# A change to a kernel

A Trainium2 kernel in Tile. Each change is traced through the code before it is run; then its result is given, and at the end why.

## The inputs

From the reference program:

~~~python
kernel_name = 'mk_sandwich_d1_jaxref_r8_a3af0e'
~~~

The reference program's inputs, by name, type and shape:

~~~text
L0_attn_x: float32 [1, 2048, 256]
L0_attn_Wq: float32 [256, 256]
L0_attn_Wk: float32 [256, 256]
L0_attn_Wv: float32 [256, 256]
L0_attn_Wo: float32 [256, 256]
L0_attn_conv_w: float32 [256, 1, 4]
L0_attn_conv_b: float32 [256]
L0_attn_Wig: float32 [256, 256]
L0_attn_big: float32 [256]
L0_attn_Wog: float32 [256, 256]
L0_attn_bog: float32 [256]
L0_attn_Wg: float32 [256, 16]
L0_attn_bg: float32 [16]
L0_attn_vnw: float32 [16]
L0_attn_vnb: float32 [16]
L0_attn_mnw: float32 [16]
L0_attn_mnb: float32 [16]
L0_attn_gnw: float32 [256]
L0_attn_gnb: float32 [256]
L0_attn_ln1w: float32 [256]
L0_attn_ln1b: float32 [256]
L0_attn_ln2w: float32 [256]
L0_attn_ln2b: float32 [256]
L0_attn_Wgate: float32 [256, 1024]
L0_attn_Wval: float32 [256, 1024]
L0_attn_Wout: float32 [1024, 256]
L0_ffn_router_w: float32 [8, 256]
L0_ffn_w_gate: float32 [8, 256, 176]
L0_ffn_w_up: float32 [8, 256, 176]
L0_ffn_w_down: float32 [8, 176, 256]
L0_ffn_sw_gate: float32 [256, 704]
L0_ffn_sw_up: float32 [256, 704]
L0_ffn_sw_down: float32 [704, 256]
L0_ffn_shared_gate_w: float32 [256]
~~~

## The kernel

This version passes the check below. Parts that the changes do not touch are left out, as marked.

~~~python
from contextlib import ExitStack
from itertools import cycle
import concourse.bass as bass
import concourse.tile as tile
from concourse import mybir
from concourse.masks import make_identity, make_upper_triangular
from concourse._compat import with_exitstack
F32 = mybir.dt.float32
U32 = mybir.dt.uint32
I32 = mybir.dt.int32
AF = mybir.ActivationFunctionType
ALU = mybir.AluOpType
# ... lines 13 to 18 stand in the diff
TB = 256
TOPK = 2
@with_exitstack
def kernel_body(ctx: ExitStack, tc: tile.TileContext, a: dict, out: bass.AP):
    nc = tc.nc
    x = a["x"].rearrange("b t c -> (b t) c")
    y_out = out.rearrange("b t c -> (b t) c")
    T, C = x.shape
    H = a["Wg"].shape[1]
    D = C // H
    KC = C // P
    KCONV = a["conv_w"].shape[2]
    HALO = KCONV - 1
    FF = a["Wgate"].shape[1]
    NF = FF // P
    E, _, I = a["w_gate"].shape
    SI = a["sw_gate"].shape[1]
    GU = 2 * I
    WE = KC * GU + 2 * C
    NS = SI // P
    TAIL = SI - NS * P
    NT = TB // P
    NB = T // TB
    NH = NT * H
    NP = NT * TOPK
    assert T % TB == 0 and NT == 2 and KC == 2 and P < I <= 2 * P and TAIL == 64 and E == 8
    ES = T + P
    NR = T * TOPK // P + E - 1
    ROWS = E * ES + E * P
    const = ctx.enter_context(tc.tile_pool(name="const", bufs=1))
    wpool = ctx.enter_context(tc.tile_pool(name="weights", bufs=1))
    act = ctx.enter_context(tc.tile_pool(name="act", bufs=1))
    attention = ExitStack()
    att = attention.enter_context(
        tc.tile_pool(name="attention", bufs=1, side="right", reuse_waits="tile")
    )
    small = ctx.enter_context(tc.tile_pool(name="small", bufs=2))
    ps = ctx.enter_context(tc.tile_pool(name="ps", bufs=2, space=bass.MemoryType.PSUM))
    BANKS = {"A": 2, "B": 1, "M": 3, "S": 1, "D": 1}
    def psum(part):
        return ps.tile([P, 512], F32, tag=part, name=f"ps{part}", bufs=BANKS[part])
    ident = const.tile([P, P], F32, name="ident")
    make_identity(nc, ident)
    ones = const.tile([P, P], F32, name="ones")
    nc.gpsimd.memset(ones, 1.0)
    neg_half = const.tile([P, NT], F32, name="neg_half")
    nc.gpsimd.memset(neg_half, -0.5)
    earlier = const.tile([P, P], F32, name="earlier")
    make_upper_triangular(nc, earlier, diag=False)
    W = C + 2
    zeros = const.tile([P, W], F32, name="zeros")
    nc.gpsimd.memset(zeros, 0.0)
    nc.gpsimd.memset(zeros[:, C : C + 1], float(T * TOPK))
# ... lines 72 to 78 stand in the diff
    experts_iota = count[:, 0:E]
    first_rows = const.tile([P, E], F32, name="first_rows")
    block_rows = const.tile([P, NR], F32, name="block_rows")
    xs = tc.dram_tile([ROWS, W], F32, name="xs")
    ys = tc.dram_tile([T * TOPK, C], F32, name="ys")
    def in_tokens(ap, b):
        return ap[b * TB : (b + 1) * TB, :].rearrange("(n p) c -> p n c", p=P)
    x_tiles = {}
    def load_x(b):
        x_tiles[b] = act.tile([P, NT, C], F32, tag="x", name=f"x_{b}", bufs=NB)
# ... lines 89 to 101 stand in the diff
    nc.scalar.activation(warm, neg_half, AF.Silu)
    w_qk = att.tile([P, KC, 2 * C], F32, name="w_qk")
    nc.sync.dma_start(w_qk[:, :, C:], in_rows(a["Wk"]))
    w_v = att.tile([P, KC, C], F32, name="w_v")
    nc.sync.dma_start(w_v, in_rows(a["Wv"]))
    w_io = att.tile([P, KC, 2 * C], F32, name="w_io")
    nc.sync.dma_start(w_io[:, :, 0:C], in_rows(a["Wig"]))
    load_x(1)
    w_g_raw = const.tile([P, KC, H], F32, name="w_g_raw")
    nc.sync.dma_start(w_g_raw, in_rows(a["Wg"]))
    nc.sync.dma_start(w_qk[:, :, 0:C], in_rows(a["Wq"]))
# ... lines 113 to 127 stand in the diff
    nc.sync.dma_start(w_o, in_rows(a["Wo"]))
    load_x(2)
    w_gate = wpool.tile([P, KC, FF], F32, name="w_gate")
    nc.sync.dma_start(w_gate, in_rows(a["Wgate"]))
    w_val = wpool.tile([P, KC, FF], F32, name="w_val")
    nc.sync.dma_start(w_val, in_rows(a["Wval"]))
    w_out = wpool.tile([P, NF, C], F32, name="w_out")
    nc.sync.dma_start(w_out, in_rows(a["Wout"]))
    for b in range(3, NB):
        load_x(b)
    s_gu = wpool.tile([P, KC, (2 * NS + 1) * P], F32, name="s_gu")
    for c0, c1, src in (
        (0, NS * P, a["sw_gate"][:, 0 : NS * P]),
        (NS * P, 2 * NS * P, a["sw_up"][:, 0 : NS * P]),
        (2 * NS * P, 2 * NS * P + TAIL, a["sw_up"][:, NS * P :]),
        (2 * NS * P + TAIL, (2 * NS + 1) * P, a["sw_gate"][:, NS * P :]),
    ):
        nc.sync.dma_start(s_gu[:, :, c0:c1], in_rows(src))
    s_down = wpool.tile([P, NS + 1, C], F32, name="s_down")
# ... lines 147 to 153 stand in the diff
            n = src.shape[0]
            pt = psum("S")
            for k in range(KC):
                nc.tensor.transpose(
                    pt[:, k * 16 : k * 16 + n], src[:, k * P : (k + 1) * P], ident[:n, :n]
                )
# ... lines 160 to 195 stand in the diff
            y.bitcast(I32), t.bitcast(I32), -0.5, float(0x5F1FFFF9), ALU.mult, ALU.add
        )
        for by, less in ((-0.703952253, 1.68191391), (-0.50000016, 1.50000048)):
            nc.vector.tensor_tensor(w, y, y, ALU.mult)
            nc.vector.scalar_tensor_tensor(w, w, by, t, ALU.mult, ALU.mult)
            nc.vector.scalar_tensor_tensor(y, w, less, y, ALU.add, ALU.mult)
    def stats(part, src):
        nt = src.shape[1]
        st = small.tile([P, nt, 6], F32, tag=f"st{part}", name="ln_st")
        mv = small.tile([P, nt, 2], F32, tag=f"mv{part}", name="ln_mv")
        for n in range(nt):
# ... lines 207 to 215 stand in the diff
        rs = small.tile([P, nt], F32, tag=f"rs{part}", name="ln_rs")
        nc.gpsimd.tensor_scalar(rs, mv[:, :, 1], EPS, None, ALU.add)
        nc.gpsimd.tensor_tensor(rs, rs, neg_half[:, 0:nt], ALU.pow)
        return mv, rs
    def normalize(part, dst, src, mv, rs):
        nt = src.shape[1]
        nb = small.tile([P, nt], F32, tag=f"nb{part}", name="ln_nb")
        nc.vector.scalar_tensor_tensor(nb, mv[:, :, 0], -1.0, rs, ALU.mult, ALU.mult)
        for n in range(nt):
            nc.scalar.activation(
                dst[:, n, :], src[:, n, :], AF.Identity, bias=nb[:, n : n + 1],
                scale=rs[:, n : n + 1],
            )
    def heads(t):
        return t.rearrange("p n (h d) -> p (n h) d", d=D)
    def per_head(s):
        return s.unsqueeze(2).to_broadcast([P, NH, D])
    def over_heads(row):
        return row.unsqueeze(1).to_broadcast([P, NH, D])
    def center(dst, src):
        total = small.tile([P, NH], F32, tag="hn_sum", name="hn_sum")
        nc.vector.tensor_reduce(total, heads(src), AX.X, ALU.add)
# ... lines 238 to 247 stand in the diff
            for n in range(NT):
                nc.tensor.transpose(
                    pt[:, k * TB + n * P : k * TB + (n + 1) * P], src[:, n, k * P : (k + 1) * P],
                    ident,
                )
        return pt.rearrange("p (k t) -> p k t", k=KC)
    def product(po, lhs, rhs):
        for i in range(len(lhs)):
            nc.tensor.matmul(po, lhs[i], rhs[i], start=(i == 0), stop=(i == len(lhs) - 1))
    def tok(n):
        return slice(n * P, (n + 1) * P)
    live = [{} for _ in range(NB)]
    seen = const.tile([P, 2, E], F32, name="seen")
# ... lines 261 to 435 stand in the diff
        rhs = [t["h2T"][:, k, :] for k in range(KC)]
        total = psum("D")
        hids = []
        LAG = 2
        nothing = zeros[:, 0:C].bitcast(mybir.dt.bfloat16)
        nc.tensor.matmul(total, nothing[:, 0:P], nothing, start=True, stop=False)
        def down(f):
            for n in range(NT):
                nc.tensor.matmul(
                    total[:, n * C : (n + 1) * C], hids[f][:, tok(n)], w_out[:, f, :],
                    start=False, stop=(f == NF - 1 and n == NT - 1),
                )
        for f in range(NF):
            po = psum("M")
            product(po[:, 0:TB], [w_gate[:, k, tok(f)] for k in range(KC)], rhs)
            product(po[:, TB:], [w_val[:, k, tok(f)] for k in range(KC)], rhs)
            hid = act.tile([P, TB], F32, tag="hid", name=f"hid_{b}_{f}", bufs=4)
            nc.scalar.activation(hid, po[:, 0:TB], AF.Silu)
            nc.vector.tensor_tensor(hid, hid, po[:, TB:], ALU.mult)
            hids.append(hid)
            if f >= LAG:
                down(f - LAG)
            yield
        for f in range(NF - LAG, NF):
            down(f)
        yield
        nc.vector.tensor_tensor(h1, h1, total.rearrange("p (n c) -> p n c", n=NT), ALU.add)
        mv, rs = scale_of("M", h1)
        yield
        normalize("M", h1, h1, mv, rs)
        nc.gpsimd.tensor_tensor(y, y, h1, ALU.add)
    KEEP_FROM, LATE_FROM, AHEAD = 4, 5, 3
    NG = 2 * NB
    scatters, returns = [], []
    def apart(inst, others):
        for other in others:
            tc.declare_no_dep(inst, other, reason="every pair and every padding has its own rows")
        others.append(inst)
    def after(inst, others):
        for other in others:
            tc.add_manual_dep(
                inst, other.name,
                mybir.DependencyInfo(mybir.DependencyClass.Sync, mybir.DependencyReason.DATA),
                reason="reads rows that it may have written",
            )
    def route(b):
        t = live[b]
        ln = act.tile([P, NT, W], F32, tag="ln3", name=f"ln3_{b}", bufs=2)
        mv, rs = scale_of("R", x_tiles[b])
        yield
        normalize("R", ln[:, :, 0:C], x_tiles[b], mv, rs)
        nc.gpsimd.tensor_copy(ln[:, :, C], first_pair[:, b * NT : (b + 1) * NT])
        yield
        yT = act.tile([P, KC, TB], F32, tag="yT", name=f"yT_{b}", bufs=NB - KEEP_FROM + 1)
        nc.scalar.copy(yT, to_channels("M", ln))
        yield
        po = psum("M")
        for n in range(NT):
            product(
                po[:, n * 16 : n * 16 + E + 1],
                [yT[:, k, tok(n)] for k in range(KC)], [w_r[:, k, :] for k in range(KC)],
            )
        lg = small.tile([P, NT, E + 1], F32, tag="lg", name=f"lg_{b}")
        nc.vector.tensor_copy(
            lg, po[:, 0 : NT * 16].rearrange("p (n e) -> p n e", n=NT)[:, :, 0 : E + 1]
# ... lines 501 to 511 left out
        shape = [P, NP, E]
# ... lines 513 to 530 left out
        at = small.tile([P, NT, TOPK, E], F32, tag="at", name=f"at_{b}")
# ... lines 532 to 538 left out
        rows = small.tile([P, NP], I32, tag="rows", name=f"rows_{b}")
# ... lines 540 to 551 left out
        nc.scalar.activation(th, th, AF.Tanh, scale=0.5)
# ... lines 553 to 556 left out
        t.update(yT=yT, wt=wt)
    part_of = {}
    all_banks = cycle("MAMDBMAS")
    def shared(b, banks=cycle("S")):
# ... lines 561 to 564 left out
        for f in range(NS + 1):
            po = psum(next(banks))
# ... lines 567 to 579 left out
        for n in range(NT):
            pn = psum(next(banks))[:, 0:C]
# ... lines 582 to 585 left out
            gate = t["wt"][:, n, 2:3]
# ... lines 587 to 599 left out
    def tables():
# ... lines 601 to 606 left out
        steps = T // P
        shape = [P, E, steps]
# ... lines 609 to 617 left out
        shape = [P, NR, E]
# ... lines 619 to 623 left out
        of = small.tile([P, NR], F32, tag="of", name="of", bufs=1)
# ... lines 625 to 635 left out
    def number(ap, engine, most):
        return nc.values_load(
            ap, engines=(engine,), min_val=0, max_val=most, skip_runtime_bounds_check_because=why
        )
    def fill(pad_i):
        for e in range(E):
            at = number(pad_i[0:1, e : e + 1], SP, ROWS - P)
            apart(nc.sync.dma_start(xs[bass.ds(at, P), :], zeros).ins, scatters)
    def routed(i, row_i, off_i, of):
        at = number(row_i[0:1, i : i + 1], SP, ROWS - P)
        xb = moe.tile([P, W], F32, tag="xb", name=f"xb_{i}", bufs=4)
        after(nc.sync.dma_start(xb, xs[bass.ds(at, P), :]).ins, scatters)
        pt = psum("A")
# ... lines 649 to 651 left out
        nc.vector.tensor_copy(xT, pt[:, 0 : KC * P].rearrange("p (k t) -> p k t", k=KC))
        pair = small.tile([P, 1], I32, tag="pair", name=f"pair_{i}", bufs=5)
# ... lines 654 to 656 left out
        yield
        off = number(off_i[0:1, i : i + 1], PE, (E - 1) * WE)
        po = psum("M")
        product(
            po[:, 0:GU], [xT[:, k, :] for k in range(KC)],
            [m_w[:, bass.ds(off + k * GU, GU)] for k in range(KC)],
        )
        h = padded[:, i % 2, :]
        nc.scalar.activation(h[:, 0:I], po[:, 0:I], AF.Silu)
        nc.vector.tensor_tensor(h[:, 0:I], h[:, 0:I], po[:, I:GU], ALU.mult)
        yield
        pt = psum("B")
        for k in range(2):
            nc.tensor.transpose(pt[:, tok(k)], h[:, tok(k)], ident)
        hT = moe.tile([P, 2, P], F32, tag="hT", name=f"hT_{i}", bufs=2)
        nc.scalar.copy(hT, pt[:, 0 : 2 * P].rearrange("p (k t) -> p k t", k=2))
        yield
        po = psum("D")
        product(
            po[:, 0:C], [hT[:, 0, :], hT[:, 1, :]],
            [m_w[:, bass.ds(off + KC * GU + k * C, C)] for k in range(2)],
        )
        yb = moe.tile([P, C], F32, tag="yb", name=f"yb_{i}", bufs=2)
        nc.scalar.copy(yb, po[:, 0:C])
# ... lines 681 to 685 left out
    def fetch(b):
        g = [moe.tile([P, NT, C], F32, tag="g", name=f"g{n}_{b}", bufs=NG) for n in range(NT)]
# ... lines 688 to 692 left out
    def combine(b, n, g):
        f_ = part_of[b][:, n, :]
        for j in range(TOPK):
            share = live[b]["wt"][:, n, j : j + 1]
            if b >= LATE_FROM and not j:
                nc.scalar.activation(f_, g[n][:, j, :], AF.Copy, scale=share)
            else:
                nc.vector.scalar_tensor_tensor(f_, g[n][:, j, :], share, f_, ALU.mult, ALU.add)
    def finish(b, halves):
        scales = [(hs, *scale_of("R", part_of[b][:, hs, :])) for hs in halves]
        yield
        for hs, mv, rs in scales:
            f_ = part_of[b][:, hs, :]
            normalize("R", f_, f_, mv, rs)
            nc.vector.tensor_tensor(f_, f_, x_tiles[b][:, hs, :], ALU.add)
            nc.sync.dma_start(in_tokens(y_out, b)[:, hs, :], f_)
    def finish_last(b, n):
        f_ = part_of[b][:, n : n + 1, :]
        mv, rs = scale_of("R", f_)
        nc.vector.tensor_scalar(f_[:, 0, :], f_[:, 0, :], mv[:, 0, 0:1], None, ALU.subtract)
        nc.vector.scalar_tensor_tensor(
            f_[:, 0, :], f_[:, 0, :], rs[:, 0:1], x_tiles[b][:, n, :], ALU.mult, ALU.add
        )
# ... lines 716 to 748 stand in the diff
            closed = True
            attention.close()
            moe = ctx.enter_context(
                tc.tile_pool(name="experts", bufs=1, side="right", reuse_waits="tile")
# ... lines 753 to 756 left out
            for k in range(KC):
                for j, nm in enumerate(("w_gate", "w_up")):
                    c0 = k * GU + j * I
                    nc.sync.dma_start(
                        m_we[:, :, c0 : c0 + I], a[nm][:, k * P : (k + 1) * P, :].rearrange("e p i -> p e i")
                    )
            nc.sync.dma_start(
                m_we[:, :, KC * GU : KC * GU + C], a["w_down"][:, 0:P, :].rearrange("e p h -> p e h")
            )
# ... lines 766 to 772 stand in the diff
        for _ in shared(b, all_banks):
            pass
    padded = moe.tile([P, 2, C], F32, name="padded")
    nc.gpsimd.memset(padded[:, :, I:], 0.0)
    late = {b: shared(b, all_banks) for b in range(LATE_FROM, NB)}
    for _ in range(AHEAD):
        next(late[LATE_FROM])
    blocks = [routed(i, row_i, off_i, of) for i in range(NR)]
    for i in range(NR + 3):
        for lag in range(4):
            if 0 <= i - lag < NR:
                next(blocks[i - lag], None)
    order = (5, 0, 1, 6, 2, 3, 7, 4)
    for b in range(LATE_FROM, NB):
        new_part(b)
    fetched = {b: fetch(b) for b in order}
    jobs = []
    ends = []
    for b in order:
        for n in range(NT):
            jobs.append(lambda b=b, n=n: combine(b, n, fetched[b]))
            if ends:
                jobs.append(ends.pop(0))
        if b < LATE_FROM:
            run = finish(b, [slice(0, NT)])
            ends += [lambda run=run: next(run, None)] * 2
    jobs = iter(jobs + ends)
    def work():
        next(jobs, lambda: None)()
    ends = []
    for b in range(LATE_FROM, NB):
        for step, _ in enumerate(late[b]):
            for run in ends:
                next(run, None)
# ... lines 807 to 809 left out
            if b == NB - 1 and step > NS:
                finish_last(b, step - NS - 1)
        ends.append(finish(b, [slice(0, NT)]))
_ATTN = [
    "x", "Wq", "Wk", "Wv", "Wo", "conv_w", "conv_b", "Wig", "big", "Wog", "bog", "Wg", "bg",
    "vnw", "vnb", "mnw", "mnb", "gnw", "gnb", "ln1w", "ln1b", "ln2w", "ln2b",
# ... lines 816 to 822 left out
def kernel(**inputs):
# ... lines 824 to 828 left out
    for name, short in _INS.items():
        v = _np.ascontiguousarray(inputs[name])
        arrays[f"in_{name}_dram"] = v
        args[short] = nc.dram_tensor(
            f"in_{name}_dram", v.shape, mybir.dt.from_np(v.dtype), kind="ExternalInput"
# ... lines 834 to 839 left out
~~~

## The check

Each version is built for the chip and then run in the instruction-level simulator with its race detector on. The run must end, and the outputs must be finite and agree with the reference within bounds. A version can fail by a data race, a semaphore race, a deadlock, NaN or inf, wrong values, a read of memory that it has not written, or a refusal by the build. The simulator fills memory that was never written with NaN and refuses most reads of bytes that still belong to an earlier tile. Tile gives a tile its slot at its first write; tiles of one tag take their slots in the order in which the code first writes them, while other ready work may be reordered; a deadlock over slots is found when the kernel is built. The race detector takes semaphore waits and drains, with what follows from them, as order. Queue order serves between TensorE's matmuls and transposes, except in the row-tile case below; on another engine it does not order a compute instruction's write after an earlier compute instruction's read, whatever the distance. It also counts as data races, when nothing orders them, two engines on one PSUM bank and 32-partition quadrant, reads included; two matmuls from different row tiles of one tiling mode into one bank and quadrant; and two Pool instructions in which different Q7 cores both read or both write the same 16 partitions, the cores being counted from each operand's start partition. A wait on an engine's compute instruction covers its earlier compute instructions. Most reads of SBUF or PSUM bytes last written under another tensor's name are refused, padding included.

## Change 1, to the kernel above

~~~diff
--- before.py
+++ after.py
@@ -13,6 +13,7 @@
 AX = mybir.AxisListType
 SP, PE = mybir.EngineType.SP, mybir.EngineType.PE
 DVE, POOL = mybir.EngineType.DVE, mybir.EngineType.Pool
+ACT = mybir.EngineType.Activation
 P = 128
 EPS = 1e-5
 L2_EPS = 1e-12
@@ -72,7 +73,6 @@
     first_pair_i = const.tile([P, NB * NT], I32, name="first_pair_i")
     nc.gpsimd.iota(first_pair_i, [[P * TOPK, NB * NT]], base=0, channel_multiplier=TOPK)
     first_pair = const.tile([P, NB * NT], F32, name="first_pair")
-    nc.gpsimd.tensor_copy(first_pair, first_pair_i)
     count_i = const.tile([P, NR], I32, name="count_i")
     nc.gpsimd.iota(count_i, [[1, NR]], base=0, channel_multiplier=0)
     count = const.tile([P, NR], F32, name="count")
@@ -89,13 +89,15 @@
         nc.sync.dma_start(x_tiles[b], in_tokens(x, b))
     def in_rows(ap):
         return ap.rearrange("(k p) n -> p k n", p=P)
-    first, second = ("ln1w", "ln1b", "conv_b"), ("ln2w", "ln2b", "gnw", "gnb", "big", "bog")
-    setup = [act.tile([P, NT, C], F32, tag="h1", name=f"setup{i}", bufs=3) for i in range(2)]
-    first_rows_, second_rows = setup[0][0 : len(first), 0, :], setup[0][0 : len(second), 1, :]
-    bg_row, r_rows = setup[1][0:1, 0, :], setup[1][0 : E + 1, 1, :]
+    first, gate_names = ("ln1w", "ln1b", "conv_b"), ("big", "bog")
+    out_names = ("ln2w", "ln2b", "gnw", "gnb")
+    setup = [act.tile([P, NT, C], F32, tag="h1", name=f"setup{i}", bufs=3) for i in range(3)]
+    in_rows_, gate_rows = setup[0][0 : len(first), 0, :], setup[0][0 : len(gate_names), 1, :]
+    bg_row, out_rows = setup[1][0:1, 0, :], setup[1][0 : len(out_names), 1, :]
+    r_rows = setup[2][0 : E + 1, 0, :]
     load_x(0)
     for r, nm in enumerate(first):
-        nc.scalar.dma_start(first_rows_[r : r + 1, :], a[nm].unsqueeze(0))
+        nc.scalar.dma_start(in_rows_[r : r + 1, :], a[nm].unsqueeze(0))
     conv_w = const.tile([P, KC, KCONV], F32, name="conv_w")
     nc.scalar.dma_start(conv_w, a["conv_w"].rearrange("(k p) o j -> p k (o j)", p=P))
     warm = const.tile([P, NT], F32, name="warm")
@@ -113,15 +115,17 @@
     nc.sync.dma_start(w_io[:, :, C:], in_rows(a["Wog"]))
     bg_raw = const.tile([1, H], F32, name="bg_raw")
     head_rows = {nm: const.tile([P, D], F32, name=nm) for nm in ("vnw", "vnb", "mnw", "mnb")}
-    def load_small():
-        rows = {nm: second_rows[r : r + 1, :] for r, nm in enumerate(second)}
-        for nm in ("big", "bog"):
-            nc.gpsimd.dma_start(rows[nm], a[nm].unsqueeze(0))
+    def load_gate_rows():
+        for r, nm in enumerate(gate_names):
+            nc.gpsimd.dma_start(gate_rows[r : r + 1, :], a[nm].unsqueeze(0))
         nc.gpsimd.dma_start(bg_raw, a["bg"].unsqueeze(0))
-        for nm in second[:-2]:
-            nc.gpsimd.dma_start(rows[nm], a[nm].unsqueeze(0))
-        for nm, tile_ in head_rows.items():
-            nc.gpsimd.dma_start(tile_, a[nm].partition_broadcast(P))
+    def load_rows():
+        for nm in ("vnw", "vnb"):
+            nc.gpsimd.dma_start(head_rows[nm], a[nm].partition_broadcast(P))
+        for r, nm in enumerate(out_names):
+            nc.gpsimd.dma_start(out_rows[r : r + 1, :], a[nm].unsqueeze(0))
+        for nm in ("mnw", "mnb"):
+            nc.gpsimd.dma_start(head_rows[nm], a[nm].partition_broadcast(P))
         nc.gpsimd.dma_start(r_rows[0:E, :], a["router_w"])
         nc.gpsimd.dma_start(r_rows[E : E + 1, :], a["shared_gate_w"].unsqueeze(0))
     w_o = att.tile([P, KC, C], F32, name="w_o")
@@ -147,7 +151,8 @@
     nc.sync.dma_start(s_down[:, 0:NS, :], in_rows(a["sw_down"][0 : NS * P, :]))
     nc.sync.dma_start(s_down[0:TAIL, NS, :], a["sw_down"][NS * P :, :])
     cols_a = const.tile([P, KC, len(first)], F32, name="cols_a")
-    cols_b = const.tile([P, KC, len(second) + 1], F32, name="cols_b")
+    cols_b = const.tile([P, KC, len(gate_names) + 1], F32, name="cols_b")
+    cols_c = const.tile([P, KC, len(out_names)], F32, name="cols_c")
     w_r = const.tile([P, KC, E + 1], F32, name="w_r")
     def to_columns(*groups):
         for src, dst in groups:
@@ -160,36 +165,43 @@
             nc.vector.tensor_copy(
                 dst, pt[:, 0 : KC * 16].rearrange("p (k n) -> p k n", k=KC)[:, :, 0:n]
             )
-    ln1w, ln1b, conv_b = ([cols_a[:, k, r : r + 1] for k in range(KC)] for r in range(len(first)))
-    ln2w, ln2b, gnw, gnb, big_h, bog_h, bg_h = (
-        [cols_b[:, k, r : r + 1] for k in range(KC)] for r in range(len(second) + 1)
+    (ln1w, ln1b, conv_b), (big_h, bog_h, bg_h), (ln2w, ln2b, gnw, gnb) = (
+        [[cols[:, k, r : r + 1] for k in range(KC)] for r in range(cols.shape[2])]
+        for cols in (cols_a, cols_b, cols_c)
     )
     w_g = att.tile([P, KC, C], F32, name="w_g")
     wv_sum = const.tile([P, KC * H], F32, name="wv_sum")
     wv_heads = w_v.rearrange("p k (h d) -> p (k h) d", d=D)
-    def prepare():
+    def center_weights():
         nc.vector.tensor_reduce(wv_sum, wv_heads, AX.X, ALU.add)
         nc.vector.scalar_tensor_tensor(
             wv_heads, wv_sum.unsqueeze(2).to_broadcast([P, KC * H, D]), -1.0 / D, wv_heads,
             ALU.mult, ALU.add,
         )
-        yield
+    def spread_decay():
         nc.vector.tensor_copy(
             w_g.rearrange("p k (h r) -> p k h r", r=D),
             w_g_raw.unsqueeze(3).to_broadcast([P, KC, H, D]),
         )
+    def gate_columns():
         nc.vector.tensor_copy(
             bg_row.rearrange("o (h r) -> o h r", r=D), bg_raw.unsqueeze(2).to_broadcast([1, H, D])
         )
-        last = len(second)
-        to_columns((second_rows, cols_b[:, :, 0:last]), (bg_row, cols_b[:, :, last:]))
-        nc.vector.tensor_scalar(cols_b[:, :, 3:], cols_b[:, :, 3:], 0.5, None, ALU.mult)
-        nc.vector.tensor_scalar(cols_b[:, :, 2:3], cols_b[:, :, 2:3], 2.0, None, ALU.mult)
-        yield
+        to_columns((gate_rows, cols_b[:, :, 0:2]), (bg_row, cols_b[:, :, 2:]))
+        nc.vector.tensor_scalar(cols_b, cols_b, 0.5, None, ALU.mult)
+    def way_out_columns():
+        to_columns((out_rows, cols_c))
+        nc.vector.tensor_scalar(cols_c[:, :, 3:], cols_c[:, :, 3:], 0.5, None, ALU.mult)
+        nc.vector.tensor_scalar(cols_c[:, :, 2:3], cols_c[:, :, 2:3], 2.0, None, ALU.mult)
+    def tables_ready():
         to_columns((r_rows, w_r))
         nc.vector.tensor_copy(count, count_i)
         nc.vector.tensor_scalar(first_rows, experts_iota, float(ES), None, ALU.mult)
         nc.vector.tensor_scalar(block_rows, count, float(P), None, ALU.mult)
+        nc.gpsimd.tensor_copy(first_pair, first_pair_i)
+        nc.gpsimd.memset(seen, 0.0)
+        nc.gpsimd.memset(s_down[TAIL:, NS, :], 0.0)
+        nc.gpsimd.memset(shid[TAIL:, NS, :], 0.0)
     def rsqrt(part, y, t):
         w = small.tile(list(t.shape), F32, tag=f"rw{part}{t.shape[1]}", name="rw")
         nc.vector.tensor_scalar(
@@ -207,9 +219,13 @@
             nc.vector.bn_stats(st[:, n, :], src[:, n, :])
             nc.vector.bn_aggr(mv[:, n, :], st[:, n, :])
         return mv
-    def behind(engine):
-        traced = nc.cur_bb.bb.instructions
-        return tc.issue_after(next(i for i in reversed(traced) if i.engine == engine))
+    def behind(*engines):
+        traced, held = nc.cur_bb.bb.instructions, ExitStack()
+        for engine in engines:
+            last = next((i for i in reversed(traced) if i.engine == engine), None)
+            if last is not None:
+                held.enter_context(tc.issue_after(last))
+        return held
     def scale_of(part, src):
         mv = stats(part, src)
         nt = src.shape[1]
@@ -238,10 +254,12 @@
         nc.vector.scalar_tensor_tensor(
             heads(dst), per_head(total), -1.0 / D, heads(src), ALU.mult, ALU.add
         )
-    def sum_squares(part, dst, t):
+    def squares(part, t):
         sq = att.tile([P, NT, C], F32, tag=f"sq{part}", name="sq", bufs=2)
         nc.scalar.activation(sq, t, AF.Square)
-        nc.vector.tensor_reduce(dst, heads(sq), AX.X, ALU.add)
+        return sq
+    def head_sums(dst, t):
+        nc.vector.tensor_reduce(dst, heads(t), AX.X, ALU.add)
     def to_channels(part, src):
         pt = psum(part)
         for k in range(KC):
@@ -261,175 +279,214 @@
     shid = act.tile([P, NS + 1, TB], F32, name="shid")
     halo, last = [None], [None]
     def enter(b):
-        xt = x_tiles[b]
-        with behind(DVE) if b else ExitStack():
+        t, xt = live[b], x_tiles[b]
+        def enter_stats():
             mv = stats("L", xt)
-        sc = small.tile([P, 2, NT], F32, tag="sc", name=f"sc_{b}")
-        va = small.tile([P, NT], F32, tag="va", name=f"va_{b}")
-        nc.gpsimd.tensor_scalar(va, mv[:, :, 1], 1.0 + EPS, EPS * EPS, ALU.mult, ALU.add)
-        nc.gpsimd.tensor_tensor(sc[:, 1, :], va, neg_half[:, 0:NT], ALU.pow)
-        inner = sc[:, 1, :]
-        nc.gpsimd.tensor_scalar(sc[:, 0, :], mv[:, :, 1], EPS, None, ALU.add)
-        nc.gpsimd.tensor_tensor(sc[:, 0, :], sc[:, 0, :], neg_half, ALU.pow)
-        back = small.tile([P, NT], F32, tag="back", name=f"back_{b}", bufs=5)
-        nc.gpsimd.tensor_tensor(back, va, inner, ALU.mult)
-        nc.gpsimd.tensor_tensor(back, back, sc[:, 0, :], ALU.mult)
-        yield
-        ln = att.tile([P, NT, C], F32, tag="ln1", name=f"ln1_{b}", bufs=5)
-        normalize("L", ln, xt, mv, inner)
-        live[b].update(ln=ln, back=back)
+            inner = small.tile([P, NT], F32, tag="inner", name=f"inner_{b}", bufs=3)
+            va = small.tile([P, NT], F32, tag="va", name=f"va_{b}", bufs=3)
+            nc.gpsimd.tensor_scalar(va, mv[:, :, 1], 1.0 + EPS, EPS * EPS, ALU.mult, ALU.add)
+            nc.gpsimd.tensor_tensor(inner, va, neg_half, ALU.pow)
+            t.update(mv=mv, inner=inner, va=va)
+        def enter_back():
+            mv, inner, va = t["mv"], t["inner"], t["va"]
+            outer = small.tile([P, NT], F32, tag="outer", name=f"outer_{b}")
+            nc.gpsimd.tensor_scalar(outer, mv[:, :, 1], EPS, None, ALU.add)
+            nc.gpsimd.tensor_tensor(outer, outer, neg_half, ALU.pow)
+            back = small.tile([P, NT], F32, tag="back", name=f"back_{b}", bufs=5)
+            nc.gpsimd.tensor_tensor(back, va, inner, ALU.mult)
+            nc.gpsimd.tensor_tensor(back, back, outer, ALU.mult)
+            t.update(back=back)
+        def enter_norm():
+            ln = att.tile([P, NT, C], F32, tag="ln1", name=f"ln1_{b}", bufs=5)
+            normalize("L", ln, xt, t["mv"], t["inner"])
+            t.update(ln=ln)
+        return enter_stats, enter_back, enter_norm
     def project(b):
-        ln = live[b]["ln"]
-        hT = att.tile([P, KC, HALO + TB], F32, tag="hT", name=f"hT_{b}", bufs=3)
-        if halo[0] is None:
-            nc.gpsimd.memset(hT[:, :, 0:HALO], 0.0)
-        else:
-            nc.gpsimd.tensor_copy(hT[:, :, 0:HALO], halo[0][:, :, TB : TB + HALO])
+        t = live[b]
         banks = cycle("AMAM" if b < 3 else "A")
-        pt = to_channels(next(banks), ln)
-        for k in range(KC):
-            nc.scalar.activation(
-                hT[:, k, HALO:], pt[:, k, :], AF.Identity, bias=ln1b[k], scale=ln1w[k]
-            )
-        if b == 1:
-            nc.gpsimd.memset(seen, 0.0)
-            nc.gpsimd.memset(s_down[TAIL:, NS, :], 0.0)
-            nc.gpsimd.memset(shid[TAIL:, NS, :], 0.0)
-        halo[0] = hT
-        yield
-        xc = att.tile([P, KC, TB], F32, tag="xc", name=f"xc_{b}", bufs=2)
-        for k in range(KC):
-            nc.scalar.activation(
-                xc[:, k, :], hT[:, k, 0:TB], AF.Identity, bias=conv_b[k], scale=conv_w[:, k, 0:1]
-            )
-            for j in range(1, KCONV):
+        ss = {}
+        def hT():
+            hT_ = att.tile([P, KC, HALO + TB], F32, tag="hT", name=f"hT_{b}", bufs=3)
+            if halo[0] is None:
+                nc.gpsimd.memset(hT_[:, :, 0:HALO], 0.0)
+            else:
+                nc.gpsimd.tensor_copy(hT_[:, :, 0:HALO], halo[0][:, :, TB : TB + HALO])
+            pt = to_channels(next(banks), t["ln"])
+            for k in range(KC):
+                nc.scalar.activation(
+                    hT_[:, k, HALO:], pt[:, k, :], AF.Identity, bias=ln1b[k], scale=ln1w[k]
+                )
+            halo[0] = t["hT"] = hT_
+        def tap0():
+            t["xc"] = att.tile([P, KC, TB], F32, tag="xc", name=f"xc_{b}", bufs=2)
+            for k in range(KC):
+                nc.scalar.activation(
+                    t["xc"][:, k, :], t["hT"][:, k, 0:TB], AF.Identity, bias=conv_b[k],
+                    scale=conv_w[:, k, 0:1],
+                )
+        def tap(k, j):
+            def run():
+                xc = t["xc"][:, k, :]
                 nc.vector.scalar_tensor_tensor(
-                    xc[:, k, :], hT[:, k, j : j + TB], conv_w[:, k, j : j + 1], xc[:, k, :],
-                    ALU.mult, ALU.add,
-                )
-        nc.scalar.activation(xc, xc, AF.Silu)
-        yield
-        q = att.tile([P, NT, C], F32, tag="q", name=f"q_{b}", bufs=3)
-        k_ = att.tile([P, NT, C], F32, tag="k", name=f"k_{b}", bufs=2)
-        v = att.tile([P, NT, C], F32, tag="v", name=f"v_{b}", bufs=2)
-        lhs = [[hT[:, k, HALO + n * P : HALO + (n + 1) * P] for k in range(KC)] for n in range(NT)]
-        ss = small.tile([P, 3, NH], F32, tag="ss", name=f"ss_{b}")
-        for j, (dst, w) in enumerate(
-            ((k_, w_qk[:, :, C:]), (v, w_v), (q, w_qk[:, :, 0:C]))
-        ):
-            po = psum(next(banks))
-            for n in range(NT):
-                product(po[:, n * C : (n + 1) * C], lhs[n], [w[:, k, :] for k in range(KC)])
-            po = po.rearrange("p (n c) -> p n c", n=NT)
-            nc.scalar.copy(dst, po)
-            sum_squares("A", ss[:, j, :], dst)
-            if j == 1:
-                nc.vector.tensor_scalar(ss[:, 0, :], ss[:, 0, :], 4.0, 4.0 * L2_EPS, ALU.mult, ALU.add)
-                nc.vector.tensor_scalar(ss[:, 1, :], ss[:, 1, :], 1.0 / D, EPS, ALU.mult, ALU.add)
-                rkv = small.tile([P, 2 * NH], F32, tag="rkv", name=f"rkv_{b}")
-                rsqrt("A", rkv, ss[:, 0:2, :].rearrange("p j n -> p (j n)"))
-            yield
-        eq = small.tile([P, NH], F32, tag="eq", name=f"eq_{b}", bufs=3)
-        nc.gpsimd.tensor_scalar(eq, ss[:, 2, :], D * EPS, D * EPS * L2_EPS, ALU.mult, ALU.add)
-        yield
-        nc.vector.tensor_tensor(heads(v), heads(v), per_head(rkv[:, NH:]), ALU.mult)
-        nc.vector.tensor_tensor(heads(v), heads(v), over_heads(head_rows["vnw"]), ALU.mult)
-        nc.vector.tensor_tensor(heads(v), heads(v), over_heads(head_rows["vnb"]), ALU.add)
-        nc.vector.tensor_tensor(heads(k_), heads(k_), per_head(rkv[:, 0:NH]), ALU.mult)
-        yield
-        nc.vector.tensor_tensor(v, v, k_, ALU.mult)
-        yield
-        gates = []
-        for j, (w, bias) in enumerate(((w_io, big_h), (w_io, bog_h), (w_g, bg_h))):
-            t = att.tile([P, KC, TB], F32, tag=f"gate{j}", name=f"gate{j}_{b}", bufs=4 if j == 1 else 2)
-            po = psum(next(banks))
-            for m in range(KC):
-                c0 = (j % 2) * C + m * P
-                product(
-                    po[:, m * TB : (m + 1) * TB], [w[:, k, c0 : c0 + P] for k in range(KC)],
-                    [xc[:, k, :] for k in range(KC)],
-                )
-            for m in range(KC):
-                nc.scalar.activation(
-                    t[:, m, :], po[:, m * TB : (m + 1) * TB], AF.Tanh, bias=bias[m], scale=0.5
-                )
-            gates.append(t)
-            yield
-        ti, to, gamma = gates
-        nc.gpsimd.tensor_scalar(gamma, gamma, 0.5, 0.5, ALU.mult, ALU.add)
-        live[b].update(v=v, ti=ti, to=to, gamma=gamma, q=q, eq=eq)
+                    xc, t["hT"][:, k, j : j + TB], conv_w[:, k, j : j + 1], xc, ALU.mult, ALU.add
+                )
+            run.__name__ = f"tap{j}{k}"
+            return run
+        def silu():
+            nc.scalar.activation(t["xc"], t["xc"], AF.Silu)
+        def values(name, w, bufs):
+            def run():
+                dst = att.tile([P, NT, C], F32, tag=name, name=f"{name}_{b}", bufs=bufs)
+                po = psum(next(banks))
+                for n in range(NT):
+                    c0 = HALO + n * P
+                    product(
+                        po[:, n * C : (n + 1) * C], [t["hT"][:, k, c0 : c0 + P] for k in range(KC)],
+                        [w[:, k, :] for k in range(KC)],
+                    )
+                nc.scalar.copy(dst, po.rearrange("p (n c) -> p n c", n=NT))
+                t[name], t["sq" + name] = dst, squares("A", dst)
+            run.__name__ = name
+            return run
+        def ksum():
+            ss["kv"] = small.tile([P, 2, NH], F32, tag="ss", name=f"ss_{b}")
+            head_sums(ss["kv"][:, 0, :], t["sqk"])
+            nc.vector.tensor_scalar(
+                ss["kv"][:, 0, :], ss["kv"][:, 0, :], 4.0, 4.0 * L2_EPS, ALU.mult, ALU.add
+            )
+        def vsum():
+            head_sums(ss["kv"][:, 1, :], t["sqv"])
+            nc.vector.tensor_scalar(
+                ss["kv"][:, 1, :], ss["kv"][:, 1, :], 1.0 / D, EPS, ALU.mult, ALU.add
+            )
+            t["rkv"] = small.tile([P, 2 * NH], F32, tag="rkv", name=f"rkv_{b}")
+            rsqrt("A", t["rkv"], ss["kv"].rearrange("p j n -> p (j n)"))
+        def qsum():
+            sq = small.tile([P, NH], F32, tag="ssq", name=f"ssq_{b}")
+            head_sums(sq, t["sqq"])
+            t["eq"] = small.tile([P, NH], F32, tag="eq", name=f"eq_{b}", bufs=3)
+            nc.gpsimd.tensor_scalar(t["eq"], sq, D * EPS, D * EPS * L2_EPS, ALU.mult, ALU.add)
+        def vscale():
+            v, k_ = t["v"], t["k"]
+            nc.vector.tensor_tensor(heads(v), heads(v), per_head(t["rkv"][:, NH:]), ALU.mult)
+            nc.vector.tensor_tensor(heads(v), heads(v), over_heads(head_rows["vnw"]), ALU.mult)
+            nc.vector.tensor_tensor(heads(v), heads(v), over_heads(head_rows["vnb"]), ALU.add)
+            nc.vector.tensor_tensor(heads(k_), heads(k_), per_head(t["rkv"][:, 0:NH]), ALU.mult)
+        def vk():
+            nc.vector.tensor_tensor(t["v"], t["v"], t["k"], ALU.mult)
+        def gate(name, w, off, bias, bufs):
+            def run():
+                g = att.tile([P, KC, TB], F32, tag=name, name=f"{name}_{b}", bufs=bufs)
+                po = psum(next(banks))
+                for m in range(KC):
+                    c0 = off + m * P
+                    product(
+                        po[:, m * TB : (m + 1) * TB], [w[:, k, c0 : c0 + P] for k in range(KC)],
+                        [t["xc"][:, k, :] for k in range(KC)],
+                    )
+                for m in range(KC):
+                    nc.scalar.activation(
+                        g[:, m, :], po[:, m * TB : (m + 1) * TB], AF.Tanh, bias=bias[m], scale=0.5
+                    )
+                if name == "decay":
+                    nc.gpsimd.tensor_scalar(g, g, 0.5, 0.5, ALU.mult, ALU.add)
+                t[name] = g
+            run.__name__ = name
+            return run
+        return (
+            hT, tap0, *(tap(k, j) for k in range(KC) for j in range(1, KCONV)), silu,
+            values("k", w_qk[:, :, C:], 2), ksum, values("v", w_v, 2), vsum,
+            values("q", w_qk[:, :, 0:C], 3), qsum, vscale, vk,
+            gate("gate_in", w_io, 0, big_h, 2), gate("decay", w_g, 0, bg_h, 2),
+            gate("gate_out", w_io, C, bog_h, 4),
+        )
     def remember(b):
         t = live[b]
-        u = t["ti"]
         bank = "S" if b < NB - 1 else "A"
-        nc.vector.scalar_tensor_tensor(u, u, 1.0, to_channels(bank, t["v"]), ALU.add, ALU.mult)
-        mem = att.tile([P, KC, TB], F32, tag="mem", name=f"mem_{b}", bufs=2)
-        for k in range(KC):
-            nc.vector.tensor_tensor_scan(
-                mem[:, k, :], t["gamma"][:, k, :], u[:, k, :],
-                0.0 if last[0] is None else last[0][:, k, TB - 1 : TB], ALU.mult, ALU.add,
-            )
-        last[0] = mem
-        yield
-        pt = psum(bank)
-        for n in range(NT):
+        sm = small.tile([P, NH], F32, tag="sm", name=f"sm_{b}", bufs=2)
+        rm = small.tile([P, NH], F32, tag="rm", name=f"rm_{b}", bufs=2)
+        def scan():
+            u = t["gate_in"]
+            nc.vector.scalar_tensor_tensor(
+                u, u, 1.0, to_channels(bank, t["v"]), ALU.add, ALU.mult
+            )
+            mem = att.tile([P, KC, TB], F32, tag="mem", name=f"mem_{b}", bufs=2)
             for k in range(KC):
-                nc.tensor.transpose(
-                    pt[:, n * C + k * P : n * C + (k + 1) * P], mem[:, k, tok(n)], ident
-                )
-        o = att.tile([P, NT, C], F32, tag="o", name=f"o_{b}", bufs=2)
-        center(o, pt.rearrange("p (n c) -> p n c", n=NT))
-        sm = small.tile([P, NH], F32, tag="sm", name=f"sm_{b}")
-        rm = small.tile([P, NH], F32, tag="rm", name=f"rm_{b}")
-        sum_squares("B", sm, o)
-        nc.vector.tensor_scalar(sm, sm, 1.0 / D, EPS, ALU.mult, ALU.add)
-        rsqrt("B", rm, sm)
-        yield
-        nc.vector.tensor_tensor(heads(o), heads(o), per_head(rm), ALU.mult)
-        nc.vector.tensor_tensor(heads(o), heads(o), over_heads(head_rows["mnw"]), ALU.mult)
-        nc.vector.tensor_tensor(heads(o), heads(o), over_heads(head_rows["mnb"]), ALU.add)
-        yield
-        nc.vector.tensor_tensor(o, o, t["q"], ALU.mult)
-        center(o, o)
-        s2 = small.tile([P, NH], F32, tag="sm", name=f"s2_{b}")
-        r2 = small.tile([P, NH], F32, tag="rm", name=f"r2_{b}")
-        sum_squares("B", s2, o)
-        nc.vector.tensor_tensor(s2, s2, t["eq"], ALU.add)
-        rsqrt("B", r2, s2)
-        nc.vector.tensor_tensor(heads(o), heads(o), per_head(r2), ALU.mult)
-        t.update(o=o)
+                nc.vector.tensor_tensor_scan(
+                    mem[:, k, :], t["decay"][:, k, :], u[:, k, :],
+                    0.0 if last[0] is None else last[0][:, k, TB - 1 : TB], ALU.mult, ALU.add,
+                )
+            last[0] = t["mem"] = mem
+        def memT():
+            pt = psum(bank)
+            for n in range(NT):
+                for k in range(KC):
+                    nc.tensor.transpose(
+                        pt[:, n * C + k * P : n * C + (k + 1) * P], t["mem"][:, k, tok(n)], ident
+                    )
+            t["o"] = att.tile([P, NT, C], F32, tag="o", name=f"o_{b}", bufs=2)
+            center(t["o"], pt.rearrange("p (n c) -> p n c", n=NT))
+            t["sqo"] = squares("B", t["o"])
+        def msum():
+            head_sums(sm, t["sqo"])
+            nc.vector.tensor_scalar(sm, sm, 1.0 / D, EPS, ALU.mult, ALU.add)
+            rsqrt("B", rm, sm)
+        def oscale():
+            o = t["o"]
+            nc.vector.tensor_tensor(heads(o), heads(o), per_head(rm), ALU.mult)
+            nc.vector.tensor_tensor(heads(o), heads(o), over_heads(head_rows["mnw"]), ALU.mult)
+            nc.vector.tensor_tensor(heads(o), heads(o), over_heads(head_rows["mnb"]), ALU.add)
+        def oq():
+            nc.vector.tensor_tensor(t["o"], t["o"], t["q"], ALU.mult)
+            center(t["o"], t["o"])
+            t["sqo"] = squares("B", t["o"])
+        def osum():
+            head_sums(sm, t["sqo"])
+            nc.vector.tensor_tensor(sm, sm, t["eq"], ALU.add)
+            rsqrt("B", rm, sm)
+        def onorm():
+            nc.vector.tensor_tensor(heads(t["o"]), heads(t["o"]), per_head(rm), ALU.mult)
+        return scan, memT, msum, oscale, oq, osum, onorm
     def leave(b):
         t = live[b]
-        o = t["o"]
-        pt = to_channels("B", o)
-        oT = att.tile([P, KC, TB], F32, tag="oT", name=f"oT_{b}", bufs=2)
-        for k in range(KC):
-            nc.scalar.activation(oT[:, k, :], pt[:, k, :], AF.Identity, bias=gnb[k], scale=gnw[k])
-        nc.vector.scalar_tensor_tensor(oT, t["to"], 1.0, oT, ALU.add, ALU.mult)
-        yield
-        po = psum("B")
-        h1 = act.tile([P, NT, C], F32, tag="h1", name=f"h1_{b}", bufs=3)
-        for n in range(NT):
-            pn = po[:, n * C : (n + 1) * C]
-            product(pn, [oT[:, k, tok(n)] for k in range(KC)], [w_o[:, k, :] for k in range(KC)])
-        for n in range(NT):
-            pn = po[:, n * C : (n + 1) * C]
-            nc.vector.scalar_tensor_tensor(
-                h1[:, n, :], t["ln"][:, n, :], t["back"][:, n : n + 1], pn, ALU.mult, ALU.add
-            )
-        yield
-        ln = att.tile([P, NT, C], F32, tag="ln2", name=f"ln2_{b}", bufs=2)
-        mv, rs = scale_of("B", h1)
-        yield
-        normalize("B", ln, h1, mv, rs)
-        yield
-        h2T = act.tile([P, KC, TB], F32, tag="h2T", name=f"h2T_{b}", bufs=2)
-        pt = to_channels("B", ln)
-        for k in range(KC):
-            nc.scalar.activation(
-                h2T[:, k, :], pt[:, k, :], AF.Identity, bias=ln2b[k], scale=ln2w[k]
-            )
-        t.update(h1=h1, h2T=h2T)
+        def oT():
+            pt = to_channels("B", t["o"])
+            oT_ = att.tile([P, KC, TB], F32, tag="oT", name=f"oT_{b}", bufs=2)
+            for k in range(KC):
+                nc.scalar.activation(
+                    oT_[:, k, :], pt[:, k, :], AF.Identity, bias=gnb[k], scale=gnw[k]
+                )
+            nc.vector.scalar_tensor_tensor(oT_, t["gate_out"], 1.0, oT_, ALU.add, ALU.mult)
+            t["oT"] = oT_
+        def h1():
+            po = psum("B")
+            h = act.tile([P, NT, C], F32, tag="h1", name=f"h1_{b}", bufs=3)
+            for n in range(NT):
+                product(
+                    po[:, n * C : (n + 1) * C], [t["oT"][:, k, tok(n)] for k in range(KC)],
+                    [w_o[:, k, :] for k in range(KC)],
+                )
+            for n in range(NT):
+                nc.vector.scalar_tensor_tensor(
+                    h[:, n, :], t["ln"][:, n, :], t["back"][:, n : n + 1],
+                    po[:, n * C : (n + 1) * C], ALU.mult, ALU.add,
+                )
+            t["h1"] = h
+        def ln2_stats():
+            t["ln2"] = scale_of("B", t["h1"])
+        def ln2_norm():
+            ln = att.tile([P, NT, C], F32, tag="ln2", name=f"ln2_{b}", bufs=2)
+            normalize("B", ln, t["h1"], *t["ln2"])
+            t["ln2"] = ln
+        def h2T():
+            h2T_ = act.tile([P, KC, TB], F32, tag="h2T", name=f"h2T_{b}", bufs=2)
+            pt = to_channels("B", t["ln2"])
+            for k in range(KC):
+                nc.scalar.activation(
+                    h2T_[:, k, :], pt[:, k, :], AF.Identity, bias=ln2b[k], scale=ln2w[k]
+                )
+            t["h2T"] = h2T_
+        return oT, h1, ln2_stats, ln2_norm, h2T
     def perceptron(b):
         t = live[b]
         y, h1 = x_tiles[b], t["h1"]
@@ -716,33 +773,53 @@
         nc.sync.dma_start(in_tokens(y_out, b)[:, n : n + 1, :], f_)
     def evenly(n):
         return [(s + 0.5) * NF / n for s in range(n)]
-    turns = (
+    places = {
+        "enter_stats": -4.4, "enter_back": -4.3, "enter_norm": -3.4,
+        "hT": 0.2, "tap0": 0.3, "silu": 0.31, "k": 1.2, "ksum": 1.21, "v": 1.4, "vsum": 1.41,
+        "q": 2.2, "qsum": 2.21, "vscale": 3.3, "vk": 4.3, "gate_in": 3.5, "decay": 4.5,
+        "gate_out": 5.5,
+        "scan": 8.5, "memT": 10.1, "msum": 10.11, "oscale": 11.1, "oq": 12.3, "osum": 12.31,
+        "onorm": 12.32,
+        "oT": 16.6, "h1": 18.6, "ln2_stats": 18.8, "ln2_norm": 19.6, "h2T": 21.2,
+    }
+    places.update({f"tap{j}{k}": 0.3 + 0.001 * (k * KCONV + j) for k in range(KC) for j in range(1, KCONV)})
+    runs = (
+        (perceptron, 3, (*range(NF), 7.8, 7.9, 8.6)),
         (route, 4, (1.4, 2.0, 4.2, 5.2, 5.3, 9.2, 10.2, 10.3)),
-        (leave, 2, (0.6, 2.6, 2.8, 3.6, 5.2)),
-        (remember, 1, (0.5, 2.1, 3.1, 4.3)),
-        (project, 0, (0.2, 0.3, 1.2, 1.4, 2.2, 3.1, 3.3, 4.3, 3.5, 4.5, 5.5, 5.5)),
-        (enter, -1, (3.6, 4.6)),
-        (perceptron, 3, (*range(NF), 7.8, 7.9, 8.6)),
         (shared, NB, evenly(NS + 4)),
     )
-    early = {(enter, 1): (0.25, 0.35), (enter, 2): (0.4, 1.3), (remember, 1): (2.5, 4.1, 5.1, 6.1)}
-    early[route, NB - 1] = (1.4, 2.0, 5.6, 6.6, 6.7, 7.9, 7.9, 7.9)
-    steps = []
-    for order, (part, first, places) in enumerate(turns):
-        for b in range(part is enter, KEEP_FROM if part is shared else NB):
+    last_route = (1.4, 2.0, 5.6, 6.6, 6.7, 7.9, 7.9, 7.9)
+    by_name = {}
+    for b in range(NB):
+        for part in (enter, project, remember, leave):
+            for run in part(b):
+                by_name[run.__name__, b] = run
+    for run in (
+        center_weights, spread_decay, gate_columns, way_out_columns, load_gate_rows, load_rows,
+        tables_ready,
+    ):
+        by_name[run.__name__, 0] = run
+    opening = """
+        enter_stats enter_norm center_weights load_gate_rows hT tap0 enter_stats:1
+        tap10 tap20 tap30 tap11 tap21 tap31 k silu v spread_decay ksum enter_norm:1 load_rows q
+        gate_columns gate_in decay enter_stats:2 vsum hT:1 tap0:1 enter_back vscale vk gate_out scan
+        qsum k:1 tap10:1 tap20:1 way_out_columns memT ksum:1 tap30:1 tap11:1 v:1 enter_back:1 msum enter_norm:2
+        oscale oq q:1 hT:2 tap21:1 tap31:1 silu:1 osum onorm vsum:1 k:2 gate_in:1 oT tap0:2 decay:1 enter_back:2
+        h1 gate_out:1 ln2_stats qsum:1 v:2 ln2_norm ksum:2 vscale:1 h2T q:2 vk:1 tables_ready
+    """
+    to_columns((in_rows_, cols_a))
+    for line in opening.split():
+        name, b = line.rsplit(":", 1) if ":" in line else (line, "0")
+        with behind(DVE, POOL, ACT, PE):
+            by_name.pop((name, int(b)))()
+    steps = [(b * NF + places[name], 0, run) for (name, b), run in by_name.items() if name in places]
+    for order, (part, first, at) in enumerate(runs):
+        for b in range(KEEP_FROM if part is shared else NB):
             run = shared(b, cycle("SAA")) if part is shared else part(b)
-            for place in early.get((part, b), places):
-                if b == NB - 1:
-                    place = min(place, 7.9)
-                steps.append(((b + first) * NF + place, order, run))
-    ready = prepare()
-    steps += [(place, -1, ready) for place in (0.0, 0.9, 12.0)]
+            for place in last_route if part is route and b == NB - 1 else at:
+                place = min(place, 7.9) if b == NB - 1 else place
+                steps.append(((b + first) * NF + place, order + 1, lambda run=run: next(run, None)))
     steps.sort(key=lambda s: s[:2])
-    for _ in enter(0):
-        pass
-    to_columns((first_rows_, cols_a))
-    with behind(POOL):
-        load_small()
     closed = False
     for place, _, run in steps:
         if place >= (NB + 2) * NF and not closed:
@@ -766,7 +843,7 @@
             nc.sync.dma_start(
                 m_we[0 : I - P, :, KC * GU + C :], a["w_down"][:, P:, :].rearrange("e p h -> p e h")
             )
-        next(run, None)
+        run()
     pad_i, row_i, off_i, of = tables()
     fill(pad_i)
     for b in range(KEEP_FROM, LATE_FROM):
~~~

### Trace

1. The hunks, in order.
   - `ACT` is added as a name.
   - The early `first_pair` copy is removed.
   - The setup tiles of tag "h1" (`bufs=3`) grow from two to three, and their row slices are renamed.
   - `load_small` splits into `load_gate_rows` and `load_rows`.
   - `cols_b` is split into `cols_b` and `cols_c`.
   - `prepare` becomes five plain functions. `first_pair`, `seen` and the tails of `s_down` and `shid` are now written in `tables_ready`.
   - `behind` takes several engines.
   - `sum_squares` becomes `squares` and `head_sums` (tags "sqA", "sqB", `bufs=2`).
   - `enter`, `project`, `remember` and `leave` return lists of closures. The new small tags are "inner" and "va" (3 each), "outer" (2) and "ssq" (2).
   - The driver runs the text `opening` under `behind(DVE, POOL, ACT, PE)`, then sorts the remaining steps by place.
   - The loop calls `run()`.

2. Setup tiles on tag "h1". Could `h1_0` wait for a setup tile that is read later? `setup[0]` is read by `to_columns((in_rows_, cols_a))` and `gate_columns`, `setup[1]` by `gate_columns` and `way_out_columns`, and `setup[2]` by `tables_ready`. In `opening`, `gate_columns` (third line) precedes `h1` (last line), so slot 0 is free for `h1_0`. `h1_1` is not in `opening`, so it is traced after `tables_ready`. First writes go 0 (scalar DMA), 1 and 2 (both in `load_rows`), in tile order. This closes.

3. Rows read before they are written? `gate_columns` reads `gate_rows` and `bg_raw`, both loaded by `load_gate_rows` on the first line. `way_out_columns` reads `out_rows` from `load_rows` on the second line. `vscale` reads `vnw` and `vnb`, and `oscale` reads `mnw` and `mnb`, from the same load. `r_rows` has all E + 1 rows loaded before `tables_ready`. This closes.

4. Column order and scaling. `cols_b` holds big, bog, bg and the unpacking `(big_h, bog_h, bg_h)` agrees; all three are halved, as before. `cols_c` holds ln2w, ln2b, gnw, gnb. Column 3 (gnb) is multiplied by 0.5 and column 2 (gnw) by 2.0. Earlier, the old `cols_b` had 0.5 on columns 3 onward and 2.0 on column 2, so the constants agree.

5. Moved constants. `first_pair` and `seen` serve `route`, whose first place is 4*NF + 1.4, after `opening`. `s_down` and `shid` tails serve `shared`, which starts at NB*NF. `tables_ready` is the last word of `opening`, so each is written first. The memsets of the two tails start at partition 64 on Pool. This closes.

6. `squares` on tag "sqA", two slots. Order is `k`, `v`, `ksum`, `q`, `vsum`, `qsum`, `k:1`. The tile of `q` takes the slot of `sqk`, read last by `ksum`, which is traced before `q`. The tile of `k:1` takes the slot of `sqv`, read by `vsum`, which is earlier. This closes.

7. "xc" has two slots. `tap0:2` takes the slot of `xc_0`, whose last reader `gate_out` stands two lines earlier. "inner" and "va" have three slots, and blocks 0, 1, 2 fit. This closes.

8. The statistics tile of `enter` on tag "mvL". `stats` says `mv = small.tile([P, nt, 2], F32, tag=f"mv{part}", name="ln_mv")` with no `bufs`, and the pool is `tile_pool(name="small", bufs=2)`. So two slots serve all the "L" statistics, and `enter` is the only caller with "L". Does any reader of an old tile come after the third tile's first write?
   - `enter_stats` 0: `mv_0` takes slot 0. Readers: the Pool `va` at once, `enter_norm` next, and in `enter_back` the Pool instruction `nc.gpsimd.tensor_scalar(outer, mv[:, :, 1], EPS, None, ALU.add)`.
   - `enter_stats:1`: `mv_1` takes slot 1. Readers: its `va`, `enter_norm:1` and `enter_back:1`.
   - `enter_stats:2` (third line): `mv_2` needs slot 0 or slot 1. At that point `enter_back` 0 has not been traced: the line reads `enter_stats:2 vsum hT:1 tap0:1 enter_back`. `enter_back:1` comes on the fourth line.
   The release of a tile depends on all its accessors, so slot 0 is held until the Pool `outer` of block 0 has run, and slot 1 until that of block 1 has.

9. Could the scheduler put `enter_back` 0 ahead of `enter_stats:2`, since its data are ready early? Every word of `opening` is traced inside `with behind(DVE, POOL, ACT, PE):`, and `behind` enters `tc.issue_after(last)` for the latest instruction on each engine. The Pool edges are therefore: `enter_stats:2` traces `va` (which reads `mv_2`) and the `pow` into `inner`. `hT:1` traces the halo copy `nc.gpsimd.tensor_copy(hT_[:, :, 0:HALO], ...)`, queued behind that `pow`. `enter_back` 0 traces `outer`, queued behind the halo copy. The `pow` reads `va_2`, which the first Pool instruction writes. So `outer` of block 0 cannot be placed before the Pool read of `mv_2`.

10. Closing the circle with the concrete instructions:
   - Pool `outer_0` is ordered after the Pool halo copy of `hT:1`, and that after the Pool `va_2` and `pow`.
   - Pool `va_2` reads `mv_2`, so it needs the DVE `bn_aggr` of block 2.
   - That `bn_aggr` is the first write of `mv_2`, so it needs a slot of "mvL".
   - Slot 0 is released only after `outer_0`; slot 1 only after `outer_1`, which is queued behind `outer_0`'s block on Pool.
   No third slot exists. The before version issued `sc[:, 0, :]` and `back` directly after the first `pow` of the same block, so `mv` had only `normalize` left to read it. The split of `enter_back` from `enter_stats` removed that.

11. Other places, briefly. "rkv" and "ss" have two slots: `vsum:1` is the second use, and block 2's `ksum` follows `vsum` of block 0. "sm" and "rm" are now one tile per block, reused in program order for both norms. "o" and "mem" see one block in `opening`. `behind` on the first word finds a latest instruction or skips the engine.

12. Weighing. Data flow, scaling and the setup slots close. The cycle of steps 8 to 10 depends on no timing: two slots, three first writes, and the earliest release queued behind a consumer of the third. A deadlock over slots is found as the kernel is built, so it is met before any race or value can be seen. The forecast is that the build stops on the slot of the third "mvL" tile.

Verdict before the run: it deadlocks (chance of passing: 4 in 100).

### Result

The version deadlocked.

~~~text
DeadlockException: Deadlock detected!
Tile psD_1039 (needed by I-1040, InstMatmult from kernel.py::498) is waiting for a slot of tag 'D' of pool 'ps' (bufs=1); all of that tag's slots are held by psD_743.
Tile ln_mv_318 (needed by I-320, InstBNStatsAggregate from kernel.py::220) is waiting for a slot of tag 'mvL' of pool 'small' (bufs=2); all of that tag's slots are held by ln_mv_196, ln_mv_228.
Tile ln_st_921 (needed by I-923, InstBNStats from kernel.py::219) is waiting for a slot of tag 'stL' of pool 'small' (bufs=2); all of that tag's slots are held by ln_st_317, ln_st_687.
If the tiles on a line above must be live at the same time, raise bufs= for their tag or give some of them another tag.
  line 913, in kernel: with tile.TileContext(nc) as tc:
~~~

## Trying a fix

Steps 8 to 10 found it: ln_mv_196 and ln_mv_228 are blocks 0 and 1, ln_mv_318 is block 2. The ln_st_921 and psD_1039 lines follow from it. The tag needs a third slot, matching the three of "inner" and "va".

~~~diff
--- before.py
+++ after.py
@@ -215,5 +215,7 @@
         nt = src.shape[1]
         st = small.tile([P, nt, 6], F32, tag=f"st{part}", name="ln_st")
-        mv = small.tile([P, nt, 2], F32, tag=f"mv{part}", name="ln_mv")
+        mv = small.tile(
+            [P, nt, 2], F32, tag=f"mv{part}", name="ln_mv", bufs=3 if part == "L" else 2
+        )
         for n in range(nt):
             nc.vector.bn_stats(st[:, n, :], src[:, n, :])
~~~

Blocks 0, 1 and 2 now each have a slot, and `mv_3` is first written after `opening`, when `enter_norm` and `enter_back` of block 0 are already traced. One slot adds 16 bytes per partition before padding. A recount of "k", "v", "q", "sqA", "ss", "hT" and "h1" closes within their slots. The remaining risk is a race or a wrong value that the deadlock hid in the many reordered closures. Chance of passing: 82 in 100.

The patched version passed the check.

The run confirms that a third "mvL" slot removes the cycle, and with it the waits on "stL" and "psD"; no fault showed behind it. It does not show how few slots other tags need, and the patched version was not run on a chip. The patch cures the fault, gives up no part of the change or of its order, and costs one small slot. It is not the only mend that the code allows: with `enter_back` moved ahead of `enter_stats:2` in `opening`, slot 0 would no longer wait on a Pool read queued behind block 2's, at the price of a changed order. That version was not run.

## Why change 1 failed

A tile's slot is released only after all its accessors have run, so when every slot of a tag is held, at least one holder must have no accessor ordered behind an instruction that needs the waiting tile. Here both holders had one. Before the change, `enter` computed `sc[:, 0, :]` right after the first `pow`, so the Pool reads of one block's `mv` were traced before the next block's tile.

On a chip. The build stops while the instructions are being ordered, so no program exists and nothing reaches a chip.

The trace in hindsight. Steps 8 to 10 decided it and hold. The message confirms the tag, `bufs=2` and the waiting `InstBNStatsAggregate`, which agrees with step 9: the scheduler did not move `enter_back` ahead. The pass of the patched version bears out that one more slot was what was missing.

Step 11 is false for one of its two tags: "`vsum:1` is the second use" holds for "rkv", but the second "ss" tile is allocated in `ksum:1`; the conclusion is unaffected. Step 1 calls "va" a new tag, but the earlier `enter` already had `tag="va"` with the pool's two slots; only its count rose to three. The trace did not foresee the "psD" and "stL" waits, which the message lists beside "mvL".

To carry over. When a function is split into pieces that a new order interleaves across blocks, count for each pool tag the tiles first written before the last read of the oldest one, and check whether added ordering edges put that read behind a consumer of the newest tile.
